# A change to a kernel

A Trainium2 kernel in raw Bass. Each change is traced through the code before it is run; then its result is given, and at the end why.

## The inputs

The reference program's inputs, by name, type and shape:

~~~text
L0_attn_x: float32 [8, 512, 128]
L0_attn_wq1: float32 [64, 64]
L0_attn_bq1: float32 [64]
L0_attn_wk1: float32 [64, 64]
L0_attn_bk1: float32 [64]
L0_attn_wv1: float32 [64, 64]
L0_attn_bv1: float32 [64]
L0_attn_wo1: float32 [64, 64]
L0_attn_bo1: float32 [64]
L0_attn_wq2: float32 [64, 64]
L0_attn_bq2: float32 [64]
L0_attn_wk2: float32 [64, 64]
L0_attn_bk2: float32 [64]
L0_attn_wv2: float32 [64, 64]
L0_attn_bv2: float32 [64]
L0_attn_wo2: float32 [64, 64]
L0_attn_bo2: float32 [64]
L0_attn_g1: float32 [64]
L0_attn_be1: float32 [64]
L0_attn_g2: float32 [64]
L0_attn_be2: float32 [64]
L0_attn_w_ff1: float32 [512, 128]
L0_attn_b_ff1: float32 [512]
L0_attn_w_ff2: float32 [128, 512]
L0_attn_b_ff2: float32 [128]
L0_attn_g_ff: float32 [128]
L0_attn_be_ff: float32 [128]
L0_ffn_Wg: float32 [128, 16]
L0_ffn_w1: float32 [16, 128, 512]
L0_ffn_w2: float32 [16, 512, 128]
L1_attn_Wq: float32 [128, 128]
L1_attn_Wk: float32 [128, 128]
L1_attn_Wv: float32 [128, 128]
L1_attn_Wo: float32 [128, 128]
L1_ffn_gate_w: float32 [8, 128]
L1_ffn_gate_b: float32 [8]
L1_ffn_w0: float32 [8, 256, 128]
L1_ffn_b0: float32 [8, 256]
L1_ffn_w1: float32 [8, 256, 128]
L1_ffn_b1: float32 [8, 256]
L1_ffn_w2: float32 [8, 128, 256]
L1_ffn_b2: float32 [8, 128]
~~~

## The kernel

This version passes the check below. Parts that the changes do not touch are left out, as marked.

~~~python
import math
from contextlib import ExitStack
import numpy as np
import concourse.bass as bass
from concourse import mybir
F32, BF16 = mybir.dt.float32, mybir.dt.bfloat16
U32, I32 = mybir.dt.uint32, mybir.dt.int32
ALU = mybir.AluOpType
ACT = mybir.ActivationFunctionType
AX = mybir.AxisListType
P = 128
NB, S, D = 8, 512, 128
QT = S // P
NT = NB * QT
# ... lines 15 to 17 left out
STRIP = 64
PARTS = 6
ROW_ALIBI = PARTS * HD
ROW_SHIFT = ROW_ALIBI + 3
ROW_END = ROW_SHIFT + 2
VW = 32
SCALE = 1.0 / math.sqrt(HD)
EPS = 1e-5
MASK = -1.0e30
BIG = 3.0e38
E0, F0 = 16, 512
CAP = NB * S // E0
FC0 = F0 // P
E1, F1, TOP = 8, 256, 2
FC1 = F1 // P
SLOTS1 = 2 * P
CT1 = SLOTS1 // P
TILES1 = NB * S * TOP // SLOTS1 + E1
FILLS = NB * S // SLOTS1
PACK1 = 2 * F1 + FC1 * D + 2 * FC1 + D
C_IDENT = 0
C_HOLT = C_IDENT + P
N_HOLT = QT * (QT + 1) // 2
C_BEFORE = C_HOLT + N_HOLT * P
C_MASK_QK = C_BEFORE + P
C_MASK_KQ = C_MASK_QK + P
C_EXP0 = C_MASK_KQ + P
C_EXP1 = C_EXP0 + E0
C_FILL = C_EXP1 + E1
C_DUMP = C_FILL + FILLS
C_TILE = C_DUMP + NT
C_END = C_TILE + TILES1
def holt_block(st, tt):
    return st * QT - st * (st - 1) // 2 + tt - st
def constants():
    c = np.zeros((P, C_END), np.float32)
    n = np.arange(P)
    c[:, C_IDENT:C_IDENT + P] = np.eye(P)
    c[:, C_BEFORE:C_BEFORE + P] = n[:, None] < n[None, :]
    row, col = n[:, None] % STRIP, n[None, :STRIP]
    c[:, C_MASK_QK:C_MASK_QK + P] = np.where(n[None, :] > n[:, None], MASK, 0)
    c[:, C_MASK_KQ:C_MASK_KQ + STRIP] = MASK
    c[:, C_MASK_KQ + STRIP:C_MASK_KQ + P] = np.where(col < row, MASK, 0)
    c[:, C_EXP0:C_EXP0 + E0] = np.arange(E0) - E0
    c[:, C_EXP1:C_EXP1 + E1] = np.arange(E1) - E1
    c[:, C_FILL:C_FILL + FILLS] = SLOTS1 * np.arange(FILLS)
    c[:, C_DUMP:C_DUMP + NT] = E0 * CAP + P * np.arange(NT)[None, :] + n[:, None]
    c[:, C_TILE:C_TILE + TILES1] = np.arange(TILES1)
    alpha, beta = 0.1, 0.1
    level, trend = np.zeros(S), np.zeros(S)
    level[0] = 1.0
    rows = [level]
    for t in range(1, S):
        x = np.zeros(S)
        x[t] = 1.0
        new = alpha * x + (1 - alpha) * (level + trend)
        trend = beta * (new - level) + (1 - beta) * trend
        level = new
        rows.append(level)
    holt = np.stack(rows, 1)
    for st in range(QT):
        for tt in range(st, QT):
            at = C_HOLT + holt_block(st, tt) * P
            c[:, at:at + P] = holt[st * P:(st + 1) * P, tt * P:(tt + 1) * P]
    return c
def alibi():
    base = 2.0 ** (-8.0 / H)
    slopes = np.array([np.float32(base ** i) for i in range(1, H + 1)], np.float32)
    order = [2 * g + j for j in range(2) for g in range(NG)]
    return (slopes[order][:, None] * (np.arange(S) - S // 2)[None, :].astype(np.float32)).astype(np.float32)
class Tally:
    def __init__(self, adds):
        self.adds, self.n = adds, {}
    def at(self, name):
        return self.n.get(name, 0)
    def step(self, step):
        for name, k in self.adds(step).items():
            self.n[name] = self.n.get(name, 0) + k
def wait(eng, sem, value):
    if value > 0:
# ... lines 98 to 104 stand in the diff
PLACES = 32
FROM_CHIP = 3
BANKS, RING, MAX_BANK, SUM_BANK, MISC_BANK = 8, 3, 3, 6, 7
MISC = {
    0: {0: [("zTa", 2)], 1: [("ln3a", -2), ("zT", 2)], 2: [("shift", 0, 1)], 3: [("ln3b", -2), ("norm", -1, QT - 1)], 4: [("q", 2)],
        5: [("onT", -1)], 6: [("k", 2)], 7: [("proj", -1)], 8: [("pmom", -1, 0), ("v", 1), ("load", 3)], 9: [("pmom", -1, 1), ("x2T", -2)],
        10: [("ln1", -1), ("z", 1)], 11: [("logits", -2)], 12: [("gather", -1), ("norm", 0, 0)], 16: [("yT", -1), ("fetch", 2, 0)],
        17: [("ff1", -1, 0)], 18: [("ff1", -1, 1)], 19: [("norm", 0, 1)], 20: [("ff1", -1, 2)], 21: [("ff1", -1, 3)],
        22: [("shift", 1, 0)], 23: [("gate", -1), ("ff2a", -1)], 24: [("ff2", -1)], 25: [("tanh", -1), ("fmom", -1, 0)], 26: [("fmom", -1, 1)],
        27: [("ln2", -1), ("norm", 0, 2), ("gz", -1)], 29: [("mix", -1)], 31: [("store", -1)]},
    1: {0: [("zT", 2)], 2: [("shift", 0, 1)], 4: [("norm", -1, QT - 1)], 6: [("q", 2)], 8: [("k", 2)], 9: [("onT", -1)],
        11: [("v", 1)], 13: [("norm", 0, 0)], 15: [("proj", -1)], 18: [("fetch", 2, 0)], 19: [("shift", 1, 0)], 21: [("norm", 0, 1)],
        29: [("norm", 0, 2)]},
}
LAST0 = {
    **MISC[0], 12: [("gather", -1)], 16: [("fetch", 2, 0)], 17: [("yT", -1)], 18: [("ff1", -1, 0)], 19: [("ff1", -1, 1)], 20: [("ff1", -1, 2)], 21: [("ff1", -1, 3)],
    27: [("ln2", -1), ("gz", -1)], 30: [("mix", -1)],
}
NEXT1 = {
    **MISC[0], 1: [], 2: [("ln3a", -2)], 3: [("ln3b", -2)], 9: [], 11: [], 6: [("x2T", -2)], 7: [("logits", -2)],
}
def mixed(d, load, *at):
    places = {}
    for place, name in zip((load, *at), ("loadx", "gather", "gate", "tanh", "gz", "mix", "store")):
        if place is not None:
            places.setdefault(place, []).append((name, d))
    return places
def merged(*tables):
    places = {}
    for table in tables:
        for place, steps in table.items():
            places.setdefault(place, []).extend(steps)
    return places
def sends(lo, *places):
    table = {}
    for t, place in enumerate(places, lo):
        table.setdefault(place, []).append(("send", 0, t))
    return table
def routed(g, choose, count, ends, slots, weigh, table):
    return merged(*({place: [("choose", 0, (g, part))]} for part, place in enumerate(choose)), {count: [("count", 0, g), ("place", 0, (g, 0))]},
                  {ends: [("place", 0, (g, 1))]}, {slots: [("place", 0, (g, 2))]}, {weigh: [("weigh", 0, g)]}, {table: [("place", 0, (g, 3))]})
EXTRA = {
    -2: {5: [("rstd0", 0, 2)], 7: [("rstd0", 0, 3)], **{8 + i: [("gates", 0, i)] for i in range(NB + 1)}},
    -1: {0: [("choose0", 0, 0)], 2: [("choose0", 0, 1)], 4: [("count0", 0)], 5: [("scan0", 0), ("wide", 0)], 9: [("fold", 0)], 14: [("slots0", 0)], 17: [("weigh0", 0)],
         18: [("send0", 0, 0)], 24: [("send0", 0, 1)]},
    0: {8: [("send0", 0, 2)], 16: [("send0", 0, 3)], 26: [("positions", 0)]},
    2: {24: [("masks", 0)]},
    NB - 3: routed(0, (13, 15, 18, 21), 25, 29, 30, 28, 31),
# ... lines 153 to 161 stand in the diff
    if layer == 0:
        (quad, kt), c = divmod(i // 4, QT), i % 4
        return c % 2, (), [(2 * quad + c // 2, kt, 0, S, 0)]
    quad, e = divmod(i, 10)
    slot, j = 2 * quad + e % 4 // 2, e % 2
    if e < 4:
        return j, (0,), [(slot, 0, 0, S, 0)]
    if e < 8:
        return j, (0, 3), [(slot, 1, P, S, 0), (slot, 3, 3 * P, S, 3 * P)]
    return j, (0, 2), [(2 * quad + k, 2, 2 * P, S, 2 * P * k) for k in range(2)]
def max_unit(i, layer):
    half, r = divmod(i, UNITS[layer] // 2)
    if layer == 0:
        slot, r = divmod(r, 2 * QT)
        return half, 1 - r % 2, [(QT * half + slot, r // 2, 0, S, 0)]
    quad, e = divmod(r, 10)
    j, first = 1 - e % 2, QT * half + 2 * quad
    slot = first + e % 4 // 2
    if e < 4:
        return half, j, [(slot, 3, 0, S, 0)]
    if e < 8:
        return half, j, [(slot, 2, 0, 3 * P, 0), (slot, 0, 0, P, 3 * P)]
    return half, j, [(first + k, 1, 0, 2 * P, 2 * P * k) for k in range(2)]
def sums_of(layer):
    if layer == 0:
        return {4 * g + 3: g for g in range(H)}
    return {10 * u + last: 3 * u + k for u in range(QUADS) for k, last in enumerate((3, 7, 9))}
def ends_quad(group, layer):
    return (group + 1) % (QT if layer == 0 else 3) == 0
def plan(b):
    def live(d):
        return 0 <= b + d < STREAM
    def layer(d):
        return min(b + d, STREAM - 1) // NB
    steps = []
    def add(name, d, arg=0):
        steps.append((name, d, arg, layer(d)))
    def misc(place):
        for k in range(2):
            for step in ({NB: LAST0, ROUTE1: NEXT1}.get(b, MISC[0]) if k == 0 else MISC[1]).get(place, []):
                if not live(step[1]) or layer(step[1]) != k or step[0] == "load" and b + step[1] < FROM_CHIP:
                    continue
                if step[0] == "fetch":
                    fetch(*step[1:])
                else:
                    add(*step)
        for step in EXTRA.get(b, {}).get(place, []):
            add(*step)
    def fetch(d, half):
        add("fetch", d, (half, NB <= b + d < NB + 2))
    def total(d, group, late):
        add("sum", d, (group, late))
        if not late and ends_quad(group, layer(d)):
            add("take", d, group // (QT if layer(d) == 0 else 3))
    scores = UNITS[layer(0)] if live(0) else 0
    maxima = UNITS[layer(1)] if live(1) else 0
    units = max(scores, maxima)
    late = {}
    if live(-1):
        last = UNITS[layer(-1)]
        late = {at + RING - last: (-1, g) for at, g in sums_of(layer(-1)).items() if at + RING >= last}
    if live(0):
        late.update({at + RING: (0, g) for at, g in sums_of(layer(0)).items()})
    if live(1):
        fetch(1, 1)
    if b == -1:
        add("rest", 0)
    if live(-1) and layer(-1) == 0:
        add("loadx", -1)
    if b == STREAM:
        for at in sorted(late):
            add("sum", late[at][0], (late[at][1], RING - 1 - at))
        for name in ("tail_take", "tail_norm", "tail_turn", "tail_out"):
            for half in range(2):
                add(name, -1, half)
        return steps
    place = 0
    for u in range(units):
        si = u if u < scores else None
        mi = u * maxima // units if maxima and (u + 1) * maxima // units > u * maxima // units else None
        if maxima == units:
            mi = u
        steps.append(("unit", 0, (si, mi, layer(1)), layer(0)))
        if scores and u - 1 in late and ends_quad(late[u - 1][1], layer(late[u - 1][0])):
            d, g = late[u - 1]
            add("take", d, g // (QT if layer(d) == 0 else 3))
        if mi is not None and (mi + 1) % (maxima // 2) == 0:
# ... lines 249 to 255 stand in the diff
        misc(place)
        place += 1
    return steps
WORK = 18 * S
def adds(step):
    name, d, arg, layer = step
    both = {"misc": 1, "misc_free": 1}
    if name == "unit":
        return {**({"scores": 1, "probs": 1} if arg[0] is not None else {}), **({"max_in": 1, "max_out": 1} if arg[1] is not None else {})}
    if name == "fetch":
        return {f"strips{arg[0]}": 16 * (4 + 4 * arg[1])}
    table = {
        "load": {"z_in": 16}, "loadx": {"x_in": 16}, "sum": {"summed": 1}, "take": {"taken": 1},
        "norm": {**both, "dve": 1}, "zTa": {}, "zT": both,
        "q": {**both, "split": 1, "pool": 3, "q_out": 16 * PARTS}, "k": {**both, "split": 1, "pool": 3, "k_out": 16 * PARTS},
        "v": both, "z": both, "shift": {**both, "shift_in": 64}, "minus": {"dve": 1, "minus": 1},
        "onT": both, "yT": both, "ff1": both, "x2T": both, "logits": both,
        "proj": both, "pmom": {"dve": 1, **({"moments": 1, "rstd": 1, "pool": 1} if arg == 1 else {})},
        "fmom": {"dve": 1, **({"moments": 1, "rstd": 1, "pool": 1} if arg == 1 else {})},
        "ln1": {"pool": 3, "y": 1, "yb": 1}, "ff2a": {},
        "ff2": both,
        "ln2": {"pool": 2, "s": 1}, "gather": {"rows": 16 * QT * (1 if layer == 0 else TOP)},
        "gate": {"gate_in": 1, "pool": 0 if layer == 0 else 1}, "tanh": {"gate_tanh": 1}, "gz": {"gate_out": 1},
        "mix": {"pool": 1, "x2": 1}, "store": {"x2_out": 16}, "tail_take": {"tail_taken": 1},
        "tail_norm": {"tail_norm_in": 1, "tail_norm": 1, "dve": 1}, "tail_turn": {"tail_turn_in": 1, "tail_turn": 1},
        "tail_out": {"tail_out_in": 1, "tail_free": 1, "x2": 1, "x2_out": 16},
        "ln3a": {"dve": 1, "moments": 1, "rstd": 1, "pool": 1}, "ln3b": {"xn2": 1},
        "gates": {}, "rstd0": {}, "choose0": {}, "count0": {}, "scan0": {}, "slots0": {}, "weigh0": {}, "send0": {}, "wide": {}, "fold": both,
        "positions": {}, "masks": {}, "rest": {}, "choose": {}, "count": both, "place": {}, "weigh": {}, "send": {},
    }
    return table[name]
def batches():
    for b in range(-2, STREAM + 1):
        yield b, plan(b)
def columns(buf):
    at = [0]
    def take(n):
        at[0] += n
        return buf[:, at[0] - n:at[0]]
    return take
def attention(nc, const, psum, banks, strips, tokens, xn2, work, dram, weights, routes, out, setup_of, experts_of):
    with ExitStack() as ctx:
        def sb(name, shape, dt=F32):
            return ctx.enter_context(nc.sbuf_tensor(f"a_{name}", shape, dt))
        sems = {k: ctx.enter_context(nc.semaphore(f"a_{k}")) for k in (
            "z_in", "x_in", "scores", "probs", "summed", "taken", "misc", "misc_free", "split",
            "q_out", "k_out", "strips0", "strips1", "max_in", "max_out", "minus", "shift_in", "moments", "rstd",
            "y", "yb", "s", "rows", "gate_in", "gate_tanh", "gate_out",
            "x2", "x2_out", "xn2", "dve", "pool", "tail_taken", "tail_norm_in", "tail_norm", "tail_turn_in", "tail_turn", "tail_out_in", "tail_free")}
        ps_sum, ps_misc = banks[:, SUM_BANK, :], banks[:, MISC_BANK, :]
        q_strip, k_strip, v_aug = strips["q"], strips["k"], strips["v"]
        probs = [sb(f"probs{i}", [P, 4, S]) for i in range(2)]
        probs_c = sb("probs_c", [P, 4, S // 2])
        z_in, z_T = sb("z_in", [P, QT, D]), [sb(f"z_T{i}", [P, S]) for i in range(2)]
        whole = {k: sb(f"{k}_whole", [P, S]) for k in "qk"}
        parts = {k: sb(f"{k}_parts", [P, 3, S], BF16) for k in "qk"}
        rest = sb("rest", [P, S])
        neg_max = sb("neg_max", [P, 2, QT, NG])
        masked = sb("masked", [P, 2, S], BF16)
        minus = sb("minus", [P, QT, 2 * NG], BF16)
        shift = sb("shift", [2 * NG, S], BF16)
        o_strip = [sb(f"o_strip{i}", [P, S]) for i in range(2)]
        o_norm = [sb(f"o_norm{i}", [P, QT, D]) for i in range(2)]
        o_den = sb("o_den", [P, QT, 4])
        o_T = sb("o_T", [P, S])
        resid = [sb(f"resid{i}", [P, QT, D]) for i in range(3)]
        z, e_out, gz, sg, *others = (tokens[:, QT * i:QT * (i + 1), :] for i in range(NB))
        gathered = (others[:1], others[:TOP])
        y0, y1, y2 = others[1:]
        z_both = others[TOP:]
        take = columns(work)
        x_in, x2, s0_out, y3, y, yb, t0, t1, t2 = (take(S).rearrange("p (t d) -> p t d", t=QT) for _ in range(9))
        y_T, xn2_T, hid = take(S), take(S), take(FC0 * S).rearrange("p (c n) -> p c n", c=FC0)
        s1_out = resid
        norms = {k: (sb(f"{k}_stats", [P, n, 6]), sb(f"{k}_moments", [P, n, 2]), sb(f"{k}_veps", [P, n]), sb(f"{k}_rstd", [P, n]))
                 for k, n in (("pmom", 2 * QT), ("fmom", QT), ("ln3a", QT))}
        w_of = weights["by_layer"]
        w_ff1, w_ff2, b_ff1, bo, g12, be12, b_ff2, g_ff, be_ff, wg, bg = (weights[k] for k in (
            "w_ff1", "w_ff2", "b_ff1", "bo", "g12", "be12", "b_ff2", "g_ff", "be_ff", "gate_w1", "gate_b1"))
        bqk = {"q": weights["bqs"], "k": weights["bk"]}
        ident, ident_bf = const["ident"], const["ident_bf"]
        def by_batch(ap):
            return ap.rearrange("(b t p) d -> b p t d", b=NB, p=P)
        z_src = by_batch(dram["xn"])
        x_src = (by_batch(dram["x"]), by_batch(dram["x2"]))
        x_dst = (by_batch(dram["x2"]), by_batch(out))
# ... lines 342 to 344 left out
        routed = ((experts0_sems["placed"], 1, experts0_sems["weighed"], 3),
                  (experts1_sems["slots"], len(GROUPS1), experts1_sems["weighed"], 3 * len(GROUPS1)))
        with nc.Block() as block:
            @block.sync
            def _(sp):
                n = Tally(adds)
                setup["load_sync"](sp)
                for b, steps in batches():
# ... lines 353 to 356 left out
                    if b == MIX1:
                        experts1["tiles_sync"](sp)
                    for step in steps:
                        name, d, arg, layer = step
                        at = b + d - NB * layer
# ... lines 362 to 369 left out
                        if name == "loadx":
                            wait(sp, sems["x2"], n.at("x2"))
# ... lines 372 to 381 left out
                        if name == "fetch":
# ... lines 383 to 386 left out
                            wait(sp, sems["scores"], n.at("scores"))
# ... lines 388 to 409 left out
                        if name == "tail_out":
                            wait(sp, sems["x2"], n.at("x2") + 1)
                            sp.dma_start(x_dst[layer][at][:, 2 * arg:2 * arg + 2, :], x2[:, 2 * arg:2 * arg + 2, :]).then_inc(sems["x2_out"], 16)
                        if name == "store":
                            wait(sp, sems["x2"], n.at("x2"))
                            sp.dma_start(x_dst[layer][at], x2[:]).then_inc(sems["x2_out"], 16)
# ... lines 416 to 418 left out
            def _(pe):
# ... lines 420 to 437 left out
                for b, steps in batches():
# ... lines 439 to 442 left out
                    if b == NB - 1:
                        setup["masks_ready"](pe)
                    if b == 1 or b == MIX1:
# ... lines 446 to 449 left out
                    for step in steps:
# ... lines 451 to 453 left out
                        if name == "unit":
                            si, mi, max_layer = arg
                            q_now, k_now, q_next, k_next = q_strip[par], k_strip[par], q_strip[1 - par], k_strip[1 - par]
                            sbank, mbank = banks[:, n.at("scores") % RING, :], banks[:, MAX_BANK + n.at("max_in") % RING, :]
                            js, masked_s, score_pieces = score_unit(si, layer) if si is not None else (0, (), [])
                            half, jm, max_pieces = max_unit(mi, max_layer) if mi is not None else (0, 1, [])
                            def score_piece(i):
# ... lines 461 to 463 left out
                                if i == len(score_pieces) - 1 and not masked_s:
                                    mm.then_inc(sems["scores"], 1)
# ... lines 466 to 471 left out
                            if si is not None:
                                if si % (UNITS[layer] // 2) == 0:
                                    wait(pe, sems["shift_in"], n.at("shift_in"))
                                wait(pe, sems["probs"], n.at("probs") - (RING - 1))
                            if mi is not None:
                                if mi % (UNITS[max_layer] // 2) == 0:
# ... lines 478 to 486 left out
                            for i in range(2):
                                if masked_s:
                                    mm = mask_piece(sbank, masked_s, js, 1 - i, i == 1)
                                    mm.then_inc(sems["scores"], 1) if i == 1 else None
# ... lines 491 to 534 left out
                        if name == "zT" and layer == 1:
                            wait(pe, sems["xn2"], b + d - NB + 1)
                            claim()
                            for t in range(QT):
                                mm = pe.transpose(ps_misc[:, t * P:(t + 1) * P], xn2[:, QT * (b + d - NB) + t, :], ident[:])
# ... lines 540 to 612 left out
                            claim()
                            for t in range(QT):
                                mm = pe.transpose(ps_misc[:, t * P:(t + 1) * P], xn2[:, QT * (b + d) + t, :], ident[:])
                            mm.then_inc(sems["misc"], 1)
                        if name == "logits":
                            claim()
                            for t in range(QT):
                                mm = pe.matmul(ps_misc[:, t * E1:(t + 1) * E1], xn2_T[:, t * P:(t + 1) * P], wg[:], start=True, stop=True)
                            mm.then_inc(sems["misc"], 1)
                        n.step(step)
            @block.scalar
            def _(act):
                n = Tally(adds)
                setup["load_scalar"](act)
                for b, steps in batches():
                    if b == 0:
                        wait(act, experts0_sems["placed"], 1)
                        wait(act, experts0_sems["weighed"], 3)
                        setup["weights_ready"](act)
                    if b == 1:
                        experts0["tiles_scalar"](act)
                    if b == MIX1:
                        experts1["tiles_scalar"](act)
                    for step in steps:
                        name, d, arg, layer = step
                        at = b + d - NB * layer
                        causal, par = layer == 1, (b + d) % 2
                        if name == "unit" and arg[0] is not None:
                            si = arg[0]
                            bank = banks[:, n.at("scores") % RING, :]
                            e = si % 10
                            if si % 4 == 0 if layer == 0 else e in (0, 4, 8):
                                wait(act, sems["summed"], n.at("summed"))
                            wait(act, sems["scores"], n.at("scores") + 1)
                            if layer == 0:
                                act.activation(probs[si // 4 % 2][:, si % 4, :], bank, ACT.Exp).then_inc(sems["probs"], 1)
                            elif e < 8:
                                act.activation(probs[e // 4][:, e % 4, :], bank, ACT.Exp).then_inc(sems["probs"], 1)
                            else:
                                act.activation(probs_c[:, e - 8:4:2, :], bank.rearrange("p (k n) -> p k n", k=2), ACT.Exp).then_inc(sems["probs"], 1)
                        if name == "take":
                            wait(act, sems["summed"], n.at("summed"))
                            act.activation(o_strip[arg % 2][:], ps_sum, ACT.Copy).then_inc(sems["taken"], 1)
                        if name == "tail_take":
                            wait(act, sems["summed"], n.at("summed"))
                            part = slice(2 * P * arg, 2 * P * (arg + 1))
                            act.activation(o_strip[(QT - 1) % 2][:, part], ps_sum[:, part], ACT.Copy).then_inc(sems["tail_taken"], 1)
                        if name == "tail_turn":
                            wait(act, sems["tail_turn_in"], n.at("tail_turn_in") + 1)
                            part = slice(2 * P * arg, 2 * P * (arg + 1))
                            act.activation(o_T[:, part], banks[:, 2 + arg, part], ACT.Copy).then_inc(sems["tail_turn"], 1)
                        if name in ("zT", "onT", "yT", "x2T"):
                            wait(act, sems["misc"], n.at("misc") + 1)
                            dst = {"zT": z_T[par], "onT": o_T, "yT": y_T, "x2T": xn2_T}[name]
                            act.activation(dst[:], ps_misc, ACT.Copy).then_inc(sems["misc_free"], 1)
                        if name == "shift":
                            wait(act, sems["misc"], n.at("misc") + 1)
                            wait(act, sems["shift_in"], n.at("shift_in"))
                            act.activation(shift[:], ps_misc[0:2 * NG, :], ACT.Copy).then_inc(sems["misc_free"], 1)
                        if name == "gates":
                            setup["gates_scalar"](act, arg)
                        if name == "count0":
                            experts0["route_scalar"](act)
                            experts0["count_scalar"](act)
                        if name == "v":
                            if b + d <= 1:
                                setup["values_ready"](act)
                            wait(act, sems["misc"], n.at("misc") + 1)
                            wait(act, sems["summed"], n.at("summed"))
                            act.activation(v_aug[par][:, :, :, 0:HD], ps_misc.rearrange("p (t h v) -> p t h v", t=QT, h=H),
                                           ACT.Copy).then_inc(sems["misc_free"], 1)
                        if name in ("q", "k"):
                            if b + d == 0:
                                setup["bias_ready"](act)
                            wait(act, sems["misc"], n.at("misc") + 1)
                            wait(act, sems["split"], n.at("split") - 1)
                            act.activation(whole[name][:], ps_misc, ACT.Identity, bias=0.0 if causal else bqk[name][:, 0:1],
                                           scale=SCALE if name == "q" else 1.0).then_inc(sems["misc_free"], 1)
                        if name == "ff1":
                            wait(act, sems["misc"], n.at("misc") + 1)
                            act.activation(hid[:, arg, :], ps_misc, ACT.Relu, bias=b_ff1[:, arg:arg + 1]).then_inc(sems["misc_free"], 1)
                        if name == "proj" and layer == 1:
                            wait(act, sems["misc"], n.at("misc") + 1)
                            wait(act, sems["x2"], NB + at - 2)
                            act.activation(s1_out[at % 3][:].rearrange("p t d -> p (t d)"), ps_misc, ACT.Copy).then_inc(sems["misc_free"], 1)
                        if name == "count":
                            wait(act, sems["misc"], n.at("misc") + 1)
                            experts1["count_scalar"](act, arg).then_inc(sems["misc_free"], 1)
                            experts1["route_scalar"](act, arg)
                        if name == "tanh":
                            wait(act, sems["gate_in"], n.at("gate_in"))
                            act.activation(e_out[:], z[:], ACT.Tanh).then_inc(sems["gate_tanh"], 1)
                        n.step(step)
            @block.vector
            def _(dve):
                n = Tally(adds)
                linked = [0]
                def link(op):
                    linked[0] += 1
                    op.then_inc(sems["dve"], 1)
                    wait(dve, sems["dve"], n.at("dve") + linked[0])
                def moments_of(name, src, width, lo, hi):
                    v = src[:].rearrange("p t d -> p (t d)")
                    stats, moments, _, _ = norms[name]
                    for i in range(lo, hi):
                        op = dve.bn_stats(stats[:, i, :], v[:, i * width:(i + 1) * width])
                    link(op)
                    for i in range(lo, hi):
                        op = dve.bn_aggr(moments[:, i, :], stats[:, i, :])
                    return op
                for b, steps in batches():
                    if b == -2:
                        setup["vector"](dve)
                    if b == 0:
                        setup["weights_ready"](dve)
                    if b == NB - 1:
                        setup["masks_ready"](dve)
                    if b == 1:
                        experts0["tiles_vector"](dve)
                    if b == MIX1:
                        experts1["tiles_vector"](dve)
                    for step in steps:
                        name, d, arg, layer = step
                        at = b + d - NB * layer
                        par = (b + d) % 2
                        linked[0] = 0
                        if name == "unit" and arg[1] is not None:
                            _, mi, max_layer = arg
                            bank = banks[:, MAX_BANK + n.at("max_in") % RING, :]
                            half, j, pieces = max_unit(mi, max_layer)
                            slot, qt, *_ = pieces[0]
                            hd, e = QT * j + slot % QT, mi % 10
                            wait(dve, sems["max_in"], n.at("max_in") + 1)
                            if max_layer == 0:
                                dve.tensor_reduce(neg_max[:, half, qt, hd:hd + 1], bank, AX.X, ALU.max, negate=True).then_inc(sems["max_out"], 1)
                            else:
                                wait(dve, sems["max_out"], n.at("max_out") - 1)
                                for i, (_, qt, lo, hi, at) in enumerate(pieces):
                                    best = neg_max[:, half, qt, hd + (i if e >= 8 else 0):hd + (i if e >= 8 else 0) + 1]
                                    op = dve.tensor_tensor_reduce(masked[:, n.at("max_in") % 2, at:at + hi - lo], bank[:, at:at + hi - lo],
                                                                  const["mask_wide"][:, S - (hi - lo):S], -1.0, BIG, ALU.add, ALU.min, best)
                                op.then_inc(sems["max_out"], 1)
                        if name == "choose0":
                            if arg == 0:
                                setup["logits_ready"](dve)
                            experts0["choose_vector"](dve, arg)
                        if name == "slots0":
                            experts0["slots_vector"](dve)
                        if name == "weigh0":
                            experts0["weigh_vector"](dve)
                        if name == "wide":
                            setup["wide_vector"](dve)
                        if name == "fold":
                            wait(dve, sems["misc"], n.at("misc") + 1)
                            dve.tensor_tensor(bo[:], ps_misc[:, 0:D], bo[:], ALU.add).then_inc(sems["misc_free"], 1)
                        if name == "masks":
                            setup["masks_vector"](dve)
                        if name == "minus":
                            wait(dve, sems["max_out"], n.at("max_out"))
                            wait(dve, sems["shift_in"], n.at("shift_in"))
                            best = neg_max[:, arg, :, :]
                            link(dve.tensor_copy(minus[:, :, 0:NG], best))
                            dve.tensor_tensor(minus[:, :, NG:2 * NG], best, minus[:, :, 0:NG], ALU.subtract).then_inc(sems["minus"], 1)
                        if name == "norm":
                            wait(dve, sems["misc"], n.at("misc") + 1)
                            v = ps_misc.rearrange("p (t c v) -> p t c v", t=QT, c=4)
                            link(dve.reciprocal(o_den[:], v[:, :, :, HD]))
# ... lines 780 to 810 left out
                        if name == "place" and arg[1] == 1:
                            experts1["tile_vector"](dve, arg[0])
                        if name == "place" and arg[1] == 3:
# ... lines 814 to 816 left out
                        if name == "gz":
                            wait(dve, sems["gate_tanh"], n.at("gate_tanh"))
                            dve.scalar_tensor_tensor(gz[:], e_out[:], 1.0, z[:], ALU.add, ALU.mult).then_inc(sems["gate_out"], 1)
# ... lines 820 to 828 left out
                        if name == "tail_out":
# ... lines 830 to 832 left out
                            if arg == 0:
                                wait(dve, sems["x2"], n.at("x2"))
                            dve.tensor_tensor(sg[:, tiles, :], banks[:, 4 + arg, :].rearrange("p (t d) -> p t d", t=QT)[:, tiles, :], gz[:, tiles, :],
# ... lines 836 to 840 left out
                            dve.tensor_tensor(x2[:, tiles, :], sg[:, tiles, :], x_in[:, tiles, :], ALU.add).then_inc(sems["x2"], 1)
                        if name == "ln3a":
                            wait(dve, sems["x2"], n.at("x2"))
                            moments_of("ln3a", x2, D, 0, QT).then_inc(sems["moments"], 1)
# ... lines 845 to 851 left out
            def _(pool):
# ... lines 853 to 866 left out
                for b, steps in batches():
# ... lines 868 to 871 left out
                    if b == MIX1:
                        experts1["done_pool"](pool)
                    for step in steps:
                        name, d, arg, layer = step
                        at = b + d - NB * layer
# ... lines 877 to 901 left out
                        if name == "ln2":
# ... lines 903 to 909 left out
                        if name == "ln3b":
                            _, moments, _, rstd = norms["ln3a"]
                            wait(pool, sems["rstd"], n.at("rstd"))
                            for t in range(QT):
                                op = pool.tensor_scalar(xn2[:, QT * at + t, :], x2[:, t, :], moments[:, t, 0:1], rstd[:, t:t + 1], ALU.subtract, ALU.mult)
                            op.then_inc(sems["xn2"], 1)
                        if name == "gather":
                            wait(pool, *routed[layer][0:2])
# ... lines 918 to 923 left out
                        if name == "gate":
                            wait(pool, sems["rows"], n.at("rows"))
                            wait(pool, *routed[layer][2:4])
# ... lines 927 to 944 left out
                        if name == "place" and arg[1] == 0:
                            wait(pool, sems["misc_free"], n.at("misc_free"))
                            experts1["scan_pool"](pool, arg[0])
                        if name == "place" and arg[1] == 2:
# ... lines 949 to 956 left out
                        if name == "mix":
                            wait(pool, sems["gate_out"], n.at("gate_out"))
                            wait(pool, sems["x2"], n.at("x2"))
# ... lines 960 to 965 left out
                            link(pool.tensor_tensor(sg[:], gz[:], (s0_out if layer == 0 else s1_out[at % 3])[:], ALU.mult))
                            pool.tensor_tensor(x2[:], sg[:], x_in[:], ALU.add).then_inc(sems["x2"], 1)
# ... lines 968 to 983 left out
def running_sums(pool, link, totals, before, run, pos):
    src, k, i = totals, 1, 0
    while k < NT:
# ... lines 987 to 1017 left out
def normalise0(nc, ctx, const, banks, strips, dram, w, tokens, work, logits, weights, loads):
# ... lines 1019 to 1023 left out
    sems = {k: ctx.enter_context(nc.semaphore(f"n0_{k}")) for k in names}
# ... lines 1025 to 1104 left out
    def gates_tensor(pe, s):
        if s < NB:
# ... lines 1107 to 1120 left out
    def gates_scalar(act, s):
        if s == NB:
            act.wait_ge(sems["scored"], NB)
# ... lines 1124 to 1180 left out
        dve.tensor_copy(const["before"][:], const["all"][:, C_BEFORE:C_BEFORE + P]).then_inc(sems["casts"], 1)
# ... lines 1182 to 1217 left out
    sems = {k: ctx.enter_context(nc.semaphore(f"m0_{k}")) for k in names}
# ... lines 1219 to 1367 left out
        dve.tensor_copy(route["at"][0][:], slot[:]).then_inc(sems["placed"], 1)
# ... lines 1369 to 1403 left out
def experts1(nc, ctx, xn_all, work, const, psum, dram, w, route):
# ... lines 1405 to 1409 left out
    sems = {k: ctx.enter_context(nc.semaphore(f"m1_{k}")) for k in names}
    ps_scores, ps_max, ps_sum, ps_misc = psum
    logits, weight, at = route["logits"], route["weight"], route["at"]
# ... lines 1413 to 1576 left out
    def scan_pool(pool, g):
        link = linking_pool(pool)
        n = GROUPS1[g][1] - GROUPS1[g][0]
        before, totals = (counts[:, i * width(g):(i + 1) * width(g)].rearrange(by_expert, e=E1) for i in range(2))
        src, k, i, at_g = totals, 1, 0, tiled(pos, g)
        while k < n:
# ... lines 1583 to 1594 left out
    def tile_vector(dve, g):
# ... lines 1596 to 1605 left out
        while k < E1:
# ... lines 1607 to 1688 left out
def build(nc, w, out):
    with ExitStack() as ctx:
# ... lines 1691 to 1698 left out
        dram = {
            "x": w["x"], "xn": scratch("xn", [NB * S, D]), "x2": scratch("x2", [NB * S, D]),
            **{k: [scratch(f"{k}_rows{i}", [2 * HD, PARTS, NG, S], BF16) for i in range(2)] for k in "qk"},
            "alibi": scratch("alibi_rows", [H, ROW_SHIFT - ROW_ALIBI, S], BF16),
            "sent0": scratch("sent0", [E0 * CAP + NB * S, D]), "made0": scratch("made0", [E0 * CAP, D]),
# ... lines 1704 to 1713 left out
        routes = [{"at": [sb(f"at{n}{i}", [P, NT], U32) for i in range(k)], "weight": [sb(f"weight{n}{i}", [P, NT]) for i in range(k)]}
                  for n, k in ((0, 1), (1, TOP))]
# ... lines 1716 to 1734 left out
def layout(v):
# ... lines 1736 to 1748 left out
    return {
        "x": f["L0_attn_x"].reshape(NB * S, D), "zeros": np.zeros((P, 1024), np.float32), "consts": constants(), "alibi": alibi(),
# ... lines 1751 to 1761 left out
def kernel(**inputs):
# ... lines 1763 to 1767 left out
    out = nc.dram_tensor("out", (NB * S, D), F32, kind="ExternalOutput").ap()
    build(nc, aps, out)
    r = run_bass_kernel_spmd(nc, [{f"in_{k}": a for k, a in arrays.items()}], core_ids=[0])
    return r.results[0]["out"].reshape(NB, S, D)
~~~

## The check

Each version is built for the chip and then run in the instruction-level simulator with its race detector on. The run must end, and the outputs must be finite and agree with the reference within bounds. A version can fail by a data race, a semaphore race, a deadlock, NaN or inf, wrong values, a read of memory that it has not written, or a refusal by the build. The simulator fills memory that was never written with NaN and refuses most reads of bytes that still belong to an earlier tile.

## Change 1, to the kernel above

~~~diff
--- before.py
+++ after.py
@@ -98,7 +98,7 @@
         eng.wait_ge(sem, value)
 STREAM = 2 * NB
 ROUTE1 = NB + 1
-MIX1 = NB + 2
+MIX1 = NB + 3
 GROUPS1 = ((0, 16), (16, 24), (24, NT))
 QUADS = H // 4
 UNITS = (H * QT, 10 * QUADS)
@@ -153,9 +153,12 @@
     NB - 2: sends(0, *4 * (0,), *4 * (13,), *4 * (30,)),
     NB - 1: merged(routed(1, (12, 13, 15, 16), 18, 21, 22, 23, 25), sends(12, *4 * (17,), *4 * (30,))),
     NB: sends(20, *4 * (18,)),
-    ROUTE1: merged(routed(2, (8, 9, 10, 11), 14, 17, 18, 20, 22), sends(24, *8 * (19,))),
-    **{MIX1 + i: mixed(-2, 8, 0, 18, 22, 24, 26, 28) for i in range(4)},
-    MIX1 + 4: merged(mixed(-2, 8, 0, 9, 13, 14, 15, 17), mixed(-1, 18, 10, 20, 26, 27, 28, 30)),
+    ROUTE1: routed(2, (9, 11, 13, 15), 19, 22, 23, 24, 26),
+    ROUTE1 + 1: sends(24, *4 * (0,), *4 * (14,)),
+    MIX1: mixed(-3, 8, 0, 18, 22, 24, 26, 28),
+    MIX1 + 1: merged(mixed(-3, 8, 0, 16, 20, 22, 24, 26), mixed(-2, 27, 17)),
+    MIX1 + 2: merged(mixed(-3, None, None, 0, 4, 5, 7, 9), mixed(-2, 12, 10, 22, 26, 27, 29, 31)),
+    MIX1 + 3: merged(mixed(-2, 8, 0, 9, 13, 14, 15, 17), mixed(-1, 18, 10, 20, 26, 27, 28, 30)),
     STREAM - 1: merged(mixed(-1, 8, 0, 9, 13, 14, 18, 20), mixed(0, 21, 10, 20, 26, 27)),
 }
 def score_unit(i, layer):
@@ -249,7 +252,7 @@
             add("minus", 1, mi // (maxima // 2))
         if scores and u in late:
             total(*late[u], RING)
-        while place < PLACES and (place + 1) * units <= (u + 1) * PLACES:
+        while place < PLACES and (place + 1) * units <= (u + (2 if scores == maxima == UNITS[0] else 1)) * PLACES:
             misc(place)
             place += 1
     while place < PLACES:
~~~

### Trace

1. The hunks in order.
   - `MIX1` goes from NB+2 = 10 to NB+3 = 11. It names the batch at which `tiles_sync`, `tiles_scalar`, `tiles_vector`, the PE counterpart and `done_pool` run.
   - `EXTRA[ROUTE1]` (b=9) gets later places for group 2, and sends 24..31 move to b=10, places 0 and 14.
   - Mix rows: b=11 d=-3; b=12 d=-3 plus loadx and gather of d=-2; b=13 the rest of d=-3 plus all of d=-2; b=14 d=-2 and d=-1. They touch `x_in`, `x2`, `gathered`, `z`, `e_out`, `gz`, `sg` and `resid`, with semaphores x_in, rows, gate_*, x2 and x2_out.
   - Pacing: when scores and maxima both equal `UNITS[0]`, a misc place comes one unit sooner.

2. Sizes. `neg_max` is [P,2,QT,NG] and `hd = QT*j + slot % QT` reaches 7, so NG=8 and H=16. Then HD=8, QUADS=4, UNITS=(64,40). `PARTS*HD` = 48 plus 5 rows fits STRIP=64, which agrees.

3. Is every layer-1 batch mixed exactly once? b=11, d=-3 gives 8. b=12, d=-3 gives 9, and d=-2 starts 10 (loadx 27, gather 17). b=13, d=-3 completes 10: `zip` pairs None, None with loadx and gather, `if place is not None` drops them, and gate 0, tanh 4, gz 5, mix 7, store 9 remain. b=13, d=-2 gives 11; b=14 gives 12 and 13; b=15 gives 14 and starts 15, which the tail ends. Every batch 8..15 appears once and in order. `layer(-3)` at b=11 is 8//8 = 1, so `at` = 0. EXTRA steps skip the liveness test, but all of these are live. Keys 10, 11, 12, 13, 14 and 15 do not collide.

4. Does delaying mix overrun the three `s1_out` buffers? ACT writes `s1_out[at % 3]` in proj after `wait(act, sems["x2"], NB + at - 2)`. Proj(-1) of layer 1 is at place 15.
   - b=11: at=2, needs 8, already met by layer 0.
   - b=12: at=3, needs 9, given by mix of batch 8 at b=11 place 26.
   - b=13: at=4, needs 10, given at b=12 place 24.
   - b=14: at=5, needs 11, given at b=13 place 7.
   - b=15: at=6, needs 12, given at b=13 place 29.

   Every increment lies earlier in the plan, so the wait neither deadlocks nor lets at=3 overwrite buffer 0 before it is read. Had mix(8) gone after b=12 place 15, ACT would have stalled; it does not.

5. `gathered` for batch 10. Gate(9) at b=12 place 16 waits `rows` at n.at, before gather(10) at place 17 is counted, so its value is exact and only one gather is in flight. Gate(10) at b=13 place 0 waits with gather(10) counted. Does gather(10) overwrite rows that gate(9) still reads? Both are issued by Pool, and gate bodies and gather waits are left out. The kept b=14 row has the same spacing (gate(-2) at 9, gather(-1) at 10), and adds() gives gate of layer 1 a pool increment and `gate_in`, counters that a gather could wait on. The printed lines show no new kind of adjacency; which wait closes it is unseen.

6. `x_in` for batch 10. Loadx at b=12 place 27 follows mix(9) at 24. Sync does `wait(sp, sems["x2"], n.at("x2"))`, which is 10 there, so mix(9) has finished reading `x_in`. For batch 11, loadx at b=13 place 12 waits for 11, reached by mix(10) at place 7. The source rows of DRAM x2 were written by layer 0 long before.

7. z, e_out, gz and x2 at b=13. Gate(10) at 0 writes `z` and `z_both`. Their last reader outside Pool is gz(9) on DVE, and mix(9) on Pool waited `gate_out` first. Tanh waits `gate_in`, gz waits `gate_tanh`, mix waits `gate_out`, each after its producer. Gate(11) at 22 follows mix(10) at 7. Store(9) at b=12 place 26 precedes mix(10); lines 960 to 965 may hold the x2_out wait. Store order on `x2` in the mix rows is the same alternation as before: each mix there is followed by its own store before the next mix.

8. Routing at b=9. NEXT1 puts x2T(-2) at 6 and logits(-2) at 7, so batch 7 logits exist before choose at 9, 11, 13, 15. Count at 19, place(2,0) right after it with `wait(pool, sems["misc_free"], n.at("misc_free"))`, then ends 22, slots 23, weigh 24, table 26. This keeps the old order. Count claims the misc bank after shift(1,0) in the same place, as another entry in one common sequence.

9. Sends 24..31 at b=10. They read xn2 of batches 6 and 7; ln3b(-2) for batch 7 is at b=9 place 3. Slots for group 2 are placed at b=9 place 23. So both data and destinations precede them in the plan. They finish issuing at b=10 place 14, before the tiles at b=11. The expert code's own waits are left out, but no send is left after the tiles begin.

10. Tiles at the head of b=11 instead of 10. `work` is shared with x_in, x2, y and hid. In b=9 layer 0 uses end with ln3 and logits of batch 7; in b=10 layer-1 steps use o_T, resid, z_T and strips, not `work`. The first `work` use afterwards is loadx at b=11 place 8, the same distance from MIX1. Gather waits `routed[1][0:2]` and comes at place 0 after the tiles, as before. Does the expert code assume a ring phase? Scores issued are 512+80 = 592 (mod 3 = 1) at b=10, and 632 (mod 3 = 2) at b=11; maxima 632 (2) against 672 (0). The PE lines 446-449 are left out, so whether they wait for all probs and maxima cannot be read; nothing printed fixes a phase.

11. Pacing, b=0..6 only (b=7 has maxima 40, b=-1 has scores 0). Old: place p after unit 2p+1. New: (p+1)*64 <= (u+2)*32, so place p after unit 2p. Place 31 comes after unit 62, all 32 are emitted, and the trailing loop adds none.

12. Do norms now precede takes? Quad ends at units 15, 31, 47; the sum comes RING later at 18, 34, 50; takes at 19, 35, 51. Norms (0,0), (0,1), (0,2) at places 12, 19, 27 are now units 24, 38, 54. Quad 3 of the previous batch: sum at unit 2, take at 3, norm(-1,3) at place 3, unit 6. All still later.

13. Fetch(2,0) at place 16 moves from unit 33 to 32. It overwrites strips of the current parity, half 0, read by score units 0..31. Sync waits `scores` at n.at, 33 units counted, which includes unit 31. A correct margin of one. Had it moved two units it would still count 32.

14. Minus of half 0 is at unit 31; shift(1,0) at place 22 is unit 44. Minus of half 1 is at unit 63; shift(0,1) is at the next batch's unit 4, ahead of unit 32's `shift_in` wait. V(1) at unit 16 waits all sums, past the late ones at unit 2. All engines walk the same plan, so counts move together.

15. Weighing. No printed line yields a fault. The riskiest new access is proj overwriting `s1_out[0]` while mix(8) is delayed, closed by `wait(act, sems["x2"], NB + at - 2)`. What remains is in unseen lines: gather's wait against gate(9), and the expert tiles' bank waits. The forecast is that the version passes.

Verdict before the run: it passes the check (chance of passing: 84 in 100).

### Result

The version failed with a data race.

~~~text
RaceCondition: Single-core race (core 0)
WRITE(a_resid0) without proper synchronization with prior op READ(a_resid0) which is Pool instruction #548, but this WRITE is only synchronized with Pool instructions through #547.
Prior Instruction I-16650 :  PL TensorTensor wait:S[a_misc_free]>=224 out=[dt.float32@tokens_set+1536:[[4096, 128], [1, 512]]] in=[dt.float32@tokens_set+1024:[[4096, 128], [1, 512]], dt.float32@a_resid0_set:[[512, 128], [1, 512]]] op=AluOpType.mult  update:S[a_pool]++1
Current Instruction I-11348 : ACT Activation wait:S[a_x2]>=9 out=[dt.float32@a_resid0_set:[[512, 128], [1, 512]]] in=[dt.float32@ps_banks_set+3584:[[4096, 128], [1, 512]], 0, 1, 0] func=ActivationFunctionType.Copy  update:S[a_misc_free]++1
~~~

## Trying a fix

The ACT copy into `a_resid0` waiting `a_x2>=9` is proj of `at` 3 (8+3-2). Pool #548, reading `gz` and waiting `a_misc_free>=224`, is the first operation of mix(8), at b=11 place 26; the tallied count there is 224. Step 4 takes nine to include mix(8). But `LAST0` spreads `MISC[0]`, keeps its place 29 mix and adds another at 30, so b=8 mixes batch 7 twice. Layer 0 leaves `x2` at 9; mix(8) makes it 10. Previously tanh(9) at b=11 carried ACT past mix(8) through `gate_in`. The new `MIX1 + 1` row puts tanh(9) at b=12 place 20, after proj at 15, exposing the short count. The wait must count one more. Emptying place 29 would also serve, but would shift every later `x2` count, including any in left-out lines. No other printed `x2` wait uses a fixed count.

~~~diff
--- before.py
+++ after.py
@@ -697,5 +697,5 @@
                         if name == "proj" and layer == 1:
                             wait(act, sems["misc"], n.at("misc") + 1)
-                            wait(act, sems["x2"], NB + at - 2)
+                            wait(act, sems["x2"], NB + at - 1)
                             act.activation(s1_out[at % 3][:].rearrange("p t d -> p (t d)"), ps_misc, ACT.Copy).then_inc(sems["misc_free"], 1)
                         if name == "count":
~~~

For `at` 3 to 6 the waits become 10 to 13, exactly the mixes of batches 8 to 11, the previous readers of each buffer. These come at b=11 place 26, b=12 place 24, and b=13 places 7 and 29, always before the proj at place 15 of b=12 to 15, so no deadlock follows. Waits 7 to 9 for `at` 0 to 2 are met by layer 0. A second fault in the left-out gather or expert tile waits remains the main risk. Chance of passing: 77 in 100.

The patched version passed the check.

The pass bears out that the proj wait was one short. The patch cures the fault by making ACT wait for the mix that last read the buffer, and no printed overlap is given up; it was not run on a chip. That tanh(9) formerly "carried ACT past mix(8) through `gate_in`" rests on left-out gate lines. The double mix in `LAST0` remains: emptying place 29 now needs `NB + at - 2` back, or ACT and Pool deadlock at b=11: proj of `at` 2 at place 15 would wait for 9, which mix(8) at place 26 gives only after ACT's tanh(8) at place 22.

## Why change 1 failed

A wait with an absolute number names a particular increment only if every earlier increment has been counted; met sooner, it orders nothing after that point. The rule is in the message and the code. In the passing kernel the spacing between mix and proj, likely through the gate and tanh between them, hid the short count. By the Trainium skill's overview, engines synchronize only through semaphores, so a chip may overwrite the buffer before it is read (not run).

The trace in hindsight. Step 4 went wrong at "needs 9, given by mix of batch 8 at b=11 place 26". It assumed one `x2` increment per layer-0 batch. Its conclusions that the wait does not let "at=3 overwrite buffer 0 before it is read", and that ACT "would have stalled" had mix(8) gone after b=12 place 15, fall with it. Its line for at=2, "needs 8, already met by layer 0", is true. Step 3 counted mixes for batches 8 to 15 only; no step expanded `LAST0`.

Each proj wait in step 4 from at=3 on was therefore met one mix sooner than stated: at=4's 10 by mix(8), at=5's 11 by mix(9), at=6's 12 by mix(10). For those three an earlier `tanh` follows the needed mix and likely kept the order; for at=3 none does. In the patched version each of these waits counts the needed mix itself.

Step 6's counts are also one low: the loadx at b=12 place 27 waits for 11, and the one at b=13 place 12 for 12. Those waits use `n.at`, so their ordering conclusions stand. Step 15 named the right access but closed it with the wait that the duplicate defeats. Its "No printed line yields a fault" is false, since `LAST0` and the proj wait are both printed.

To carry over. When a schedule change moves a producer closer to a wait with a hard-coded semaphore value, count every increment from the start of the plan, expanding inherited table entries. Check also which incidental waits the old spacing supplied.
